# A change to a kernel

A Trainium2 kernel in raw Bass. Each change is traced through the code before it is run; then its result is given, and at the end why.

## The inputs

The reference program's inputs, by name, type and shape:

~~~text
x: float32 [8, 768, 32, 32]
L0_conv_W_qkv: float32 [2304, 768]
L0_conv_W_proj: float32 [768, 768]
L0_conv_b_proj: float32 [768]
L1_conv_offset: float32 [48, 2]
~~~

## The kernel

This version passes the check below. Parts that the changes do not touch are left out, as marked.

~~~python
from contextlib import ExitStack
import concourse.bass as bass
from concourse import mybir
F32 = mybir.dt.float32
F16 = mybir.dt.float16
BF16 = mybir.dt.bfloat16
I32 = mybir.dt.int32
ALU = mybir.AluOpType
ACT = mybir.ActivationFunctionType
AX_X = mybir.AxisListType.X
ABSMAX = bass.bass_isa.ReduceOp.absmax
P = 128
def gn_attention_displace(nc, x, w_qkv, w_proj, b_proj, offset, out):
    B, C, H, W = x.shape
    N = H * W
    CT = C // P
    MT = N // P
    HALF = 512
    NH = 12
    HD = C // NH
    NP = NH // 2
    G = 32
    GC = C // G
    F = offset.shape[0]
    FC = C // F
    FPT = P // FC
    MARGIN = H * W + W
    ROW = N + 2 * MARGIN
    EPS = 1e-5
    KV = 2 * C
    PC = 4 * HD
    UQ = MT // 2
    NU = NP * UQ
    RING = 8
    NA_RING = 3
    H_UP = 64.0
    W_TOP = 16384.0
    V_DOWN = 2.0 ** -19
    RND = 12582912.0
    NT = NP * MT * 2
    PU = 2 * CT
    x_t = x.rearrange("b (t p) h w -> b p t (h w)", p=P)
    out_t = out.rearrange("b (t p) h w -> b p t (h w)", p=P)
    def scratch(name, shape, dt=F32):
        return nc.dram_tensor(name, shape, dt, kind="Internal").ap()
# ... lines 46 to 51 left out
    with ctx:
        def sb(name, shape, dt=F32):
            return ctx.enter_context(nc.sbuf_tensor(name, shape, dt))
        def sem(name):
            return ctx.enter_context(nc.semaphore(name))
# ... lines 57 to 88 left out
        def small(parts, *shape):
            n = 1
            for k in shape:
                n *= k
            v = bt[0:parts, cut_at[0]:cut_at[0] + n]
            cut_at[0] += n
            if len(shape) == 2:
                v = v.rearrange("p (a b) -> p a b", b=shape[1])
            return v
# ... lines 98 to 135 left out
        ps = ctx.enter_context(nc.psum_tensor("ps", [P, 8, HALF], F32))
# ... lines 137 to 139 left out
        D_BANK = 6
# ... lines 141 to 197 left out
        s_r = sem("s_r")
        s_on = sem("s_on")
        s_ohi = sem("s_ohi")
        s_olo = sem("s_olo")
        s_x1in = [sem(f"s_x1in{t}") for t in range(CT)]
        s_xb = sem("s_xb")
# ... lines 204 to 218 left out
        def hold(eng, s):
            eng.sem_inc(s, 1)
        def run(eng, first, body, last):
            first()
            with eng.Fori(0, B - 2) as b:
                body(b, True)
            body(B - 2, False)
            last(B - 1)
        MD = (7, 7, 7, 7, 5, 5)
        ADDS_TO = [0]
        for n in MD:
            ADDS_TO.append(ADDS_TO[-1] + 2 * (n - 1))
        NADD = ADDS_TO[NP]
        def add_count(p, s, m):
            return ADDS_TO[p] + 2 * (max(m, 1) - 1) + s + 1
        def acc_of(p, s):
            return acc[:, (2 * p + s) % NA_RING, :]
        def ring_of(p, s, m):
            return ring[:, ((p * MT + m) * 2 + s) % RING, :]
        def a_count(b, h):
            return b * 48 + 16 * (h // 4 + 1)
        WU = (KV // P + CT) * CT // 3
        WKU = KV // P * CT // 3
        QUARTER = KV // P * C // 4
        def w_unit(u):
            if u < WKU:
                r, k = divmod(u, CT)
                parts = [w[:, k, :].rearrange("p (q two c) -> p q two c", two=2, c=P)[:, r % 2 * 3:r % 2 * 3 + 3, r // 2, :] for w in wkv]
                bank = ps[:, u % 4, 0:3 * P].rearrange("p (q c) -> p q c", c=P)
                return parts, scale[:, 0:1], wkv_nat, k, r, bank
            r, k = divmod(u - WKU, CT)
            parts = [w[:, k, r * 3 * P:(r + 1) * 3 * P].rearrange("p (q c) -> p q c", c=P) for w in wp]
            bank = ps[:, 4 + u % 2, 0:3 * P].rearrange("p (q c) -> p q c", c=P)
            return parts, scale[:, 1:2], wp_nat, k, r, bank
        GCH = 6
        GV = {"x": 3, "y": 1}
        def stats_to_groups(sp, k, b):
            sp.wait_ge(s_stat[k], b + 1)
            sp.dma_start(cs_rows[k].rearrange("(t p) s -> p t s", p=P), mv[k][:, :, :]).then_inc(s_cs[k], 16)
            sp.wait_ge(s_cs[k], b * 16 + 16)
            sp.dma_start(gin[k][:, :, :], cs_rows[k].rearrange("(g c) s -> g c s", c=GC)).then_inc(s_gin[k], 16)
        def stats_out(sp, k, b):
            sp.wait_ge(s_gout[k], b + 1)
            sp.dma_start(gs_rows[k].rearrange("(g c) s -> g c s", c=GC), gout[k][:, :, :]).then_inc(s_gs[k], 16)
        def stats_to_channels(sp, k, b):
            sp.wait_ge(s_gs[k], b * 16 + 16)
            sp.dma_start(rb[k][:, :, :], gs_rows[k].rearrange("(t p) s -> p t s", p=P)).then_inc(s_rb[k], 16)
        def group_var(dve, k, b):
            n = [0]
            def link(ins):
                n[0] += 1
                ins.then_inc(s_gch[k], 1)
                dve.wait_ge(s_gch[k], b * GCH + n[0])
# ... lines 272 to 282 left out
        def group_spread_x(dve, b, up):
            k = "x"
            g = gs[k]
            dve.wait_ge(s_pow[k], b + 1)
            nc.vector.tensor_scalar(gout[k][:, :, 0], gd[k][:, :], 0.0, g[:, 4:5], ALU.mult, ALU.add)
            nc.vector.tensor_scalar(g[:, 5:6], g[:, 1:2], g[:, 4:5], -1.0, ALU.mult, ALU.mult).then_inc(s_gvar[k], 1)
            dve.wait_ge(s_gvar[k], b * GV[k] + 2)
            nc.vector.tensor_scalar(gout[k][:, :, 1], gd[k][:, :], 0.0, g[:, 5:6], ALU.mult, ALU.add).then_inc(s_gvar[k], 1)
            dve.wait_ge(s_gvar[k], b * GV[k] + 3)
            nc.vector.tensor_scalar(gout[k][:, :, :], gout[k][:, :, :], up, None, ALU.mult).then_inc(s_gout[k], 1)
        def group_spread_y(dve, b):
            k = "y"
            g = gs[k]
            nc.vector.tensor_scalar(gout[k][:, :, 1], gd[k][:, :], 0.0, g[:, 1:2], ALU.mult, ALU.add)
            dve.wait_ge(s_pow[k], b + 1)
            nc.vector.tensor_scalar(gout[k][:, :, 0], gd[k][:, :], 0.0, g[:, 4:5], ALU.mult, ALU.add).then_inc(s_gout[k], 1)
        def group_pow(pool, k, b):
            pool.wait_ge(s_gvar[k], b * GV[k] + 1)
            nc.gpsimd.tensor_tensor(gs[k][:, 4:5], gs[k][:, 3:4], mhalf[:, :], ALU.pow).then_inc(s_pow[k], 1)
        @block.sync
        def _(sp):
            def a_write(b, q):
                sp.wait_ge(s_at, b * NP + q + 1)
                sp.dma_start(a_rows[2 * q:2 * q + 2, :].rearrange("h (m n) -> (h m) n", n=P), at[:, :]).then_inc(s_arow, 16)
            def a_broadcast(b, q, later):
                sp.wait_ge(s_arow, (b * NP + q) * 16 + 16)
                if later or q >= 2:
                    hold(sp, s_held_sp)
                    sp.wait_ge(s_exp, b * NT + 2 * MT * (q - 1))
                for h in (2 * q, 2 * q + 1):
                    sp.dma_start(a_sb[:, h % 4, :], a_rows[h:h + 1, :].broadcast_to((P, N))).then_inc(s_a[h % 4], 16)
            def d_rows(b, p):
                sp.wait_ge(s_dsb, b * NP + p + 1)
                for g in range(4):
                    sp.dma_start(dt_sb[32 * g:32 * g + 32, :], d_sb[32 * g:32 * g + 1, :]).then_inc(s_dt, 16)
            def r_write(b, p):
                sp.wait_ge(s_rt, b * NP + p + 1)
                sp.dma_start(r_rows.rearrange("s (a n) -> (s a) n", n=2 * N // P), dt_sb[:, :]).then_inc(s_rrow, 16)
            def r_broadcast(b, p, later):
                sp.wait_ge(s_rrow, (b * NP + p) * 16 + 16)
                if later or p:
                    hold(sp, s_held_sp)
                    sp.wait_ge(s_olo, b * NP + p)
                for s in (0, 1):
                    sp.dma_start(r_t[s * HD:(s + 1) * HD, :],
                                 r_rows[s:s + 1, :].broadcast_to((HD, N))).then_inc(s_r, 16)
# ... lines 329 to 373 left out
            def y_chain(b):
                stats_to_groups(sp, "y", b)
                stats_out(sp, "y", b)
                stats_to_channels(sp, "y", b)
            def body(b, with_next):
                y_chain(b)
                span(b + 1, b, with_next)
            def last(b):
                y_chain(b)
                for t in range(CT):
                    sp.wait_ge(s_gn, b * CT + t + 1)
                    sp.dma_start(shift_rows[t][:, MARGIN:MARGIN + N], tail_g[t]).then_inc(s_gst_tail[t], 16)
                for t in range(CT):
                    sp.wait_ge(s_fin, b * CT + t + 1)
                    sp.dma_start(out_t[b, :, t, :], x1[:, t, :]).then_inc(s_out_last[t], 16)
                for t in range(CT):
                    sp.wait_ge(s_out_last[t], 16)
# ... lines 391 to 393 left out
            def windows(t, dst, s_landed):
                nc.gpsimd.indirect_dma_start(dst, None, shift_rows[t].rearrange("c r -> (c r)").unsqueeze(0),
                                             bass.IndirectOffsetOnAxis(first_i[:, t:t + 1], 1)).then_inc(s_landed, 16)
# ... lines 397 to 439 left out
            def body(b, with_next):
                group_pow(pool, "y", b)
                layer1(b)
                if with_next:
                    group_pow(pool, "x", b + 2)
            def last(b):
                group_pow(pool, "y", b)
                for t in range(CT):
                    pool.wait_ge(s_gst_tail[t], 16)
                    hold(pool, s_held_pool)
                    windows(t, tail_g[t], s_sh_tail[t])
            run(pool, first, body, last)
        @block.scalar
        def _(act):
            def h_first(b, t):
                act.wait_ge(s_hf, b * CT + t + 1)
                nc.scalar.activation(h_sp[:, t, 0, :], y_t[t], ACT.Copy).then_inc(s_hhi, 1)
            def make_h(b):
                act.wait_ge(s_rb["x"], b * 16 + 16)
                act.wait_ge(s_pv, b * (NT // 2))
                act.wait_ge(s_acc, b * NADD)
                for t in range(CT + 1):
                    if t < CT:
                        nc.scalar.activation(y_t[t], x_in[:, t, :], ACT.Identity, bias=rb["x"][:, t, 1:2],
                                             scale=rb["x"][:, t, 0:1]).then_inc(s_hf, 1)
                    if t:
                        h_first(b, t - 1)
            def load_x(b, tiles):
                for t in tiles:
                    act.dma_start(x_in[:, t, :], x_t[b, :, t, :]).then_inc(s_xin[t], 16)
            def v_evict(b, u):
                q, g = divmod(u, UQ)
                act.wait_ge(s_bn, b * NU + u + 1)
                src = ps[:, kv_bank[u % 2], :].rearrange("p (m c) -> p m c", m=2)
                nc.scalar.activation(v_sb[:, q, 2 * g:2 * g + 2, :], src[:, :, 0:P], ACT.Copy, scale=V_DOWN).then_inc(s_vev, 1)
# ... lines 475 to 489 left out
            def d_copy(b, p, later):
                act.wait_ge(s_d, b * NP + p + 1)
                if later or p:
                    act.wait_ge(s_dt, (b * NP + p) * 64)
                nc.scalar.activation(d_sb[:, :], ps[:, D_BANK, :], ACT.Copy).then_inc(s_dsb, 1)
            def add_bias(b, t):
                act.wait_ge(s_x1in[t], b * 16 + 16)
                nc.scalar.activation(x1[:, t, :], x1[:, t, :], ACT.Identity, bias=bias[:, t:t + 1]).then_inc(s_xb, 1)
            def o_first(b, p):
                act.wait_ge(s_on, b * NP + p + 1)
                nc.scalar.activation(o_sp[:, p, 0, :], r_t, ACT.Copy).then_inc(s_ohi, 1)
            def middle_tap(b, t):
                act.wait_ge(s_sh, (b * CT + t + 1) * 16)
                if t:
                    act.wait_ge(s_fin, b * CT + t)
                nc.scalar.activation(t_t, g_t, ACT.Copy, scale=taps[:, t, 1, 1:2]).then_inc(s_tap, 1)
            def phase_a(b, beside=None):
                for u in range(2 * UQ - 1):
                    v_evict(b, u)
                    if beside is not None:
                        beside(u)
# ... lines 511 to 540 left out
            def span_end(b, later):
                d_copy(b, NP - 1, later)
                add_bias(b, CT - 2)
                o_first(b, NP - 1)
                add_bias(b, CT - 1)
            def weight_first(u):
                parts, sc, t, k, r, bank = w_unit(u)
                act.wait_ge(s_wt, u + 1)
                nc.scalar.activation(parts[0], bank, ACT.Copy, scale=sc).then_inc(s_whi, 1)
            def beside_a(u):
                if u == 2:
                    act.wait_ge(s_scale, 2)
                if u >= 2:
                    weight_first(WKU + 2 * (u - 2))
                    weight_first(WKU + 2 * (u - 2) + 1)
            def beside_span(p, m):
                if (p, m) == (0, 0):
                    for w in range(2 * (2 * UQ - 1 - 2), WU - WKU):
                        weight_first(WKU + w)
                if (p, m) == (1, 0):
                    act.wait_ge(s_sub, 1)
                    nc.scalar.activation(taps[:, :, :, :], taps[:, :, :, :], ACT.Exp, scale=-2.0).then_inc(s_tapexp, 1)
# ... lines 563 to 576 left out
            def body(b, with_next):
                span_end(b, True)
                make_h(b + 1)
                phase_a(b + 1)
                span(b + 1, b, with_next)
            def last(b):
                span_end(b, True)
                for t in range(CT):
                    act.wait_ge(s_sh_tail[t], 16)
                    if t >= 2:
                        act.wait_ge(s_fin, b * CT + t - 1)
                    nc.scalar.activation(tail_t[t % 2], tail_g[t], ACT.Copy, scale=taps[:, t, 1, 1:2]).then_inc(s_tap, 1)
            run(act, first, body, last)
        @block.vector
        def _(dve):
            def channel_stats(k, t, j, src):
                nc.vector.bn_stats(bst[k][:, t, j, :], src[:, t, j * HALF:(j + 1) * HALF]).then_inc(s_bst[k], 1)
            def channel_aggregate(k, b):
                dve.wait_ge(s_bst[k], b * PU + PU)
                hold(dve, s_held_dve)
                for t in range(CT):
                    ins = nc.vector.bn_aggr(mv[k][:, t, :], bst[k][:, t, :, :].rearrange("p j s -> p (j s)"))
                ins.then_inc(s_stat[k], 1)
            def x_stats(b, tiles):
                for t in tiles:
                    dve.wait_ge(s_xin[t], b * 16 + 16)
                    for j in (0, 1):
                        channel_stats("x", t, j, x_in)
            def h_second(b, t):
                dve.wait_ge(s_hhi, b * CT + t + 1)
                nc.vector.tensor_tensor(h_sp[:, t, 1, :], y_t[t], h_sp[:, t, 0, :], ALU.subtract).then_inc(s_hlo, 1)
            def kv_stats(b, u):
                q, g = divmod(u, UQ)
                dve.wait_ge(s_kv, b * NU + u + 1)
                for m in (0, 1):
                    for c in range(4):
                        lo = m * 2 * P + c * HD
                        ins = nc.vector.bn_stats(st[:, 2 * g + m, c, :], ps[:, kv_bank[u % 2], lo:lo + HD])
                ins.then_inc(s_bn, 1)
# ... lines 616 to 628 left out
            def k_max(b, q, later):
                dve.wait_ge(s_ktp, b * NP + q + 1)
                if later or q:
                    dve.wait_ge(s_arow, (b * NP + q) * 16)
                nc.vector.tensor_reduce(kmx1[:, :], ps_kt, AX_X, ALU.max).then_inc(s_kch, 1)
                nc.vector.tensor_copy(at[:, :], ps_at).then_inc(s_at, 1)
                dve.wait_ge(s_kch, b * NP + q + 1)
                nc.vector.tensor_scalar(kdiag[:, :], ident[0:2, 0:2], kmx1[:, 0:1], None, ALU.mult).then_inc(s_kdiag, 1)
            def k_scales(b, q):
                dve.wait_ge(s_kmp, b * NP + q + 1)
                nc.vector.tensor_tensor(coef[:, 2 * q:2 * q + 2, :], m2[:, 2:4, :],
                                        ps_km.unsqueeze(2).broadcast_to((P, 2, MT)), ALU.subtract).then_inc(s_cch, 1)
                dve.wait_ge(s_cch, b * NP + q + 1)
                nc.vector.tensor_scalar(coef[:, 2 * q:2 * q + 2, :], coef[:, 2 * q:2 * q + 2, :], var_f8[:, 0:1], 0.0,
                                        ALU.mult, ALU.min).then_inc(s_coef, 1)
# ... lines 644 to 657 left out
            def d_reciprocal(b, p):
                dve.wait_ge(s_dt, (b * NP + p) * 64 + 64)
                nc.vector.reciprocal(dt_sb[:, :], dt_sb[:, :]).then_inc(s_rt, 1)
            def o_normalise(b, p):
                dve.wait_ge(s_r, (b * NP + p) * 32 + 32)
                r2 = r_t.rearrange("p (a n) -> p a n", a=2)
                k = o_bank[p % 2]
                nc.vector.tensor_tensor(r2, ps[:, k:k + 2, :], r2, ALU.mult).then_inc(s_on, 1)
            def o_second(b, p):
                dve.wait_ge(s_ohi, b * NP + p + 1)
                nc.vector.tensor_tensor(o_sp[:, p, 1, :], r_t, o_sp[:, p, 0, :], ALU.subtract).then_inc(s_olo, 1)
            def masks_y(b):
                dve.wait_ge(s_rb["y"], b * 16 + 16)
                nc.vector.tensor_tensor(mask_y[:, :, :], mask[:, :, :], rb["y"][:, :, 0:1].broadcast_to((P, CT, W)),
                                        ALU.mult).then_inc(s_msk, 1)
            def gn(b, t, dst, wait_taps=True):
                if t == 0:
                    dve.wait_ge(s_msk, b + 1)
                elif wait_taps:
                    dve.wait_ge(s_pch, b * 4 * CT + 4 * (t - 1) + 2)
                nc.vector.scalar_tensor_tensor(dst.rearrange("p (y x) -> p y x", x=W),
                                               x1[:, t, :].rearrange("p (y x) -> p y x", x=W), rb["y"][:, t, 1:2],
                                               mask_y[:, t:t + 1, :].broadcast_to((P, H, W)),
                                               ALU.subtract, ALU.mult).then_inc(s_gn, 1)
            def taps_y(b, t, src, mid):
                sh = src.rearrange("p (y x) -> p y x", x=W)
                tp = mid.rearrange("p (y x) -> p y x", x=W)
                ky = taps[:, t, 1, :]
                n = b * 4 * CT + 4 * t
                dve.wait_ge(s_tap, b * CT + t + 1)
                nc.vector.scalar_tensor_tensor(tp[:, 1:H, :], sh[:, 0:H - 1, :], ky[:, 0:1], tp[:, 1:H, :],
                                               ALU.mult, ALU.add).then_inc(s_pch, 1)
                dve.wait_ge(s_pch, n + 1)
                nc.vector.scalar_tensor_tensor(tp[:, 0:H - 1, :], sh[:, 1:H, :], ky[:, 2:3], tp[:, 0:H - 1, :],
                                               ALU.mult, ALU.add).then_inc(s_pch, 1)
# ... lines 693 to 787 left out
                    if u:
                        dve.wait_ge(s_x1, b * PU + u)
                        channel_stats("y", (u - 1) // 2, (u - 1) % 2, x1)
                dve.wait_ge(s_x1, b * PU + PU)
                channel_stats("y", CT - 1, 1, x1)
                channel_aggregate("y", b)
            def first():
                n = [0]
                def link(ins):
                    n[0] += 1
                    ins.then_inc(s_set, 1)
                    dve.wait_ge(s_set, n[0])
                def weights_max(q, dst, src):
                    dve.wait_ge(s_wabs, q + 1)
                    nc.vector.tensor_reduce(dst, src, AX_X, ALU.max).then_inc(s_wmax, 1)
                def weight_second(u):
                    parts, sc, t, kt, r, bank = w_unit(u)
                    dve.wait_ge(s_whi, u + 1)
                    nc.vector.scalar_tensor_tensor(parts[1], bank, sc, parts[0], ALU.mult, ALU.subtract).then_inc(s_wlo, 1)
                def weights_scale(k):
                    dve.wait_ge(s_wall, k + 1)
                    link(nc.vector.tensor_reduce(inv[:, k:k + 1], wmax_all[k], AX_X, ALU.max))
                    link(nc.vector.tensor_scalar(inv[:, k:k + 1], inv[:, k:k + 1], 1e-30, 1.0 / W_TOP, ALU.max, ALU.mult))
                    nc.vector.reciprocal(scale[:, k:k + 1], inv[:, k:k + 1]).then_inc(s_scale, 1)
                    dve.wait_ge(s_scale, k + 1)
                for q in range(4):
                    weights_max(q, wmax[0][:, q:q + 1], wkv_abs[:, q * QUARTER:(q + 1) * QUARTER])
                x_stats(0, range(1))
                weights_scale(0)
                link(nc.vector.tensor_scalar(var_f[:, :], inv[:, 0:1], inv[:, 0:1], 1.0 / ((HD - 1) * H_UP * H_UP), ALU.mult, ALU.mult))
                link(nc.vector.tensor_scalar(var_f8[:, :], var_f[:, :], float(HD) ** -0.5, None, ALU.mult))
                x_stats(0, range(1, CT))
                channel_aggregate("x", 0)
                for u in range(WKU // 2):
                    weight_second(u)
                group_var(dve, "x", 0)
                group_spread_x(dve, 0, H_UP)
                for u in range(WKU // 2, WKU):
                    weight_second(u)
                for t in range(CT):
                    h_second(0, t)
                weights_max(4, wmax[1], wp_abs)
                def displacements():
                    dve.wait_ge(s_small_in, 16 * (1 + CT * FPT))
                    dve.wait_ge(s_const, 4)
                    link(nc.vector.tensor_scalar(offc, offc, 64.0, 4096.0, ALU.mult, ALU.min))
                    link(nc.vector.tensor_scalar(offc, offc, -4096.0, None, ALU.max))
                    link(nc.vector.tensor_scalar(offi, offc, RND, None, ALU.add))
                    link(nc.vector.tensor_scalar(offi, offi, RND, None, ALU.subtract))
                    link(nc.vector.tensor_tensor(offc, offc, offi, ALU.subtract))
                    for j in range(3):
                        link(nc.vector.tensor_scalar(taps[:, :, :, j], offc, float(j - 1), None, ALU.add))
                    nc.vector.tensor_tensor(taps[:, :, :, :], taps[:, :, :, :], taps[:, :, :, :], ALU.mult).then_inc(s_sub, 1)
                def normalise_taps():
                    dve.wait_ge(s_tapexp, 1)
                    for t in range(CT):
                        link(nc.vector.tensor_reduce(tsum[:, t, :], taps[:, t, :, :], AX_X, ALU.add))
                    link(nc.vector.reciprocal(tsum, tsum))
                    for j in range(3):
                        link(nc.vector.tensor_tensor(taps[:, :, :, j], taps[:, :, :, j], tsum, ALU.mult))
                def masks():
                    for t in range(CT):
                        link(nc.vector.tensor_scalar(mask[:, t, :], cols, offi[:, t, 0:1], 0.0, ALU.add, ALU.is_ge))
                        link(nc.vector.tensor_scalar(mask2[:, t, :], cols, offi[:, t, 0:1], float(W - 1), ALU.add, ALU.is_le))
                    link(nc.vector.tensor_tensor(mask[:, :, :], mask[:, :, :], mask2, ALU.mult))
                def window_starts():
                    link(nc.vector.tensor_scalar(offw, offi, float(-W), float(W), ALU.max, ALU.min))
                    link(nc.vector.tensor_scalar(rows, rows, float(ROW), None, ALU.mult))
                    link(nc.vector.scalar_tensor_tensor(first_f, offw[:, :, 1], float(-W), rows, ALU.mult, ALU.add))
                    link(nc.vector.scalar_tensor_tensor(first_f, first_f, float(MARGIN), offw[:, :, 0], ALU.add, ALU.subtract))
                    nc.vector.tensor_copy(first_i[:, :], first_f).then_inc(s_starts, 1)
                def beside_a(u):
                    if u == 1:
                        weights_scale(1)
                        link(nc.vector.tensor_scalar(proj_f[:, :], inv[:, 0:1], inv[:, 1:2], 1.0 / (H_UP * V_DOWN), ALU.mult, ALU.mult))
                    if u >= 2:
                        weight_second(WKU + 2 * (u - 2))
                        weight_second(WKU + 2 * (u - 2) + 1)
                def beside_span(p, m):
                    if (p, m) == (0, 0):
                        for w in range(2 * (2 * UQ - 1 - 2), WU - WKU):
                            weight_second(WKU + w)
                    for at_, stage in (((0, 3), displacements), ((0, 7), window_starts), ((1, 3), normalise_taps), ((1, 7), masks)):
                        if (p, m) == at_:
                            stage()
                phase_a(0, None, beside_a)
                span(0, None, True, beside_span)
                dve.wait_ge(s_starts, 1)
            def body(b, with_next):
                group_end(b, True)
                phase_a(b + 1, b)
                span(b + 1, b, with_next)
            def last(b):
                group_end(b, False)
                group_var(dve, "y", b)
                group_spread_y(dve, b)
                masks_y(b)
                for t in range(CT):
                    gn(b, t, tail_g[t], False)
                for t in range(CT):
                    taps_y(b, t, tail_g[t], tail_t[t % 2])
                    taps_x(b, t, tail_t[t % 2])
            run(dve, first, body, last)
        @block.tensor
        def _(pe):
            def kv_unit(b, u, later):
                q, g = divmod(u, UQ)
                if u >= 2:
                    pe.wait_ge(s_bn, b * NU + u - 1)
                    pe.wait_ge(s_vev, b * NU + u - 1)
                elif later:
                    pe.wait_ge(s_x1, b * PU - 5 + u)
                else:
                    pe.wait_ge(s_wlo, WKU)
                for half in (0, 1):
                    m = 2 * g + half
                    for k in range(CT):
                        if u == 0 and half == 0:
                            pe.wait_ge(s_hlo, b * CT + k + 1)
                        for n, (hp, wpart) in enumerate(((0, 0), (0, 1), (1, 0))):
                            last = nc.tensor.matmul(ps[:, kv_bank[u % 2], half * 2 * P:(half + 1) * 2 * P],
                                                    h_sp[:, k, hp, m * P:(m + 1) * P],
                                                    wkv[wpart][:, k, q * 2 * P:(q + 1) * 2 * P],
                                                    start=(k == 0 and n == 0), stop=(k == CT - 1 and n == 2))
                last.then_inc(s_kv, 1)
            def k_transpose(b, q):
                pe.wait_ge(s_kmx, b * NP + q + 1)
                nc.tensor.transpose(ps_at, av[:, :, :].rearrange("p s m -> p (s m)"), ident[:, :])
                nc.tensor.transpose(ps_kt, kmx[:, :], ident[:, :]).then_inc(s_ktp, 1)
            def k_spread(b, q):
                pe.wait_ge(s_kdiag, b * NP + q + 1)
                nc.tensor.matmul(ps_km, ones[0:2, :], kdiag[:, :], start=True, stop=True).then_inc(s_kmp, 1)
            def denominators(tiles, start, stop):
                for j in (0, 1):
                    for s in (0, 1):
                        g = 2 * s + j
                        last = nc.tensor.matmul(ps[32 * g:32 * g + 32, D_BANK, :], ones[:, 0:32],
                                                tiles[s][:, j * HALF:(j + 1) * HALF], start=start, stop=stop)
                return last
            def weigh(b, p, m, later):
                if m == 0:
                    if p == 0 and later:
                        pe.wait_ge(s_x1, b * PU)
                    if p == 1 and later:
                        pe.wait_ge(s_on, b * NP)
                    if p == 1 and not later:
                        pe.wait_ge(s_wlo, WU)
                    if p >= 2:
                        pe.wait_ge(s_on, b * NP + p - 1)
                pe.wait_ge(s_exp, b * NT + (p * MT + m) * 2 + 2)
                for j in (0, 1):
                    for s in (0, 1):
                        last = nc.tensor.matmul(
                            ps[s * HD:(s + 1) * HD, o_bank[p % 2] + j, :],
                            v_sb[:, p, m, s * HD:(s + 1) * HD],
                            ring_of(p, s, m)[:, j * HALF:(j + 1) * HALF],
                            start=(m == 0), stop=(m == MT - 1))
                if m >= MD[p]:
                    if m == MD[p] and (later or p):
                        pe.wait_ge(s_dsb, b * NP + p)
                    last = denominators([ring_of(p, s, m) for s in (0, 1)], m == MD[p], False)
                last.then_inc(s_pv, 1)
            def project(b, u, ks):
                t, j = divmod(u, 2)
                for k in ks:
                    for n, (wpart, op) in enumerate(((0, 0), (1, 0), (0, 1))):
                        last = nc.tensor.matmul(ps[:, pj_bank[u % 6], :], wp[wpart][:, k, t * P:(t + 1) * P],
                                                o_sp[:, k, op, j * HALF:(j + 1) * HALF],
                                                start=(k == 0 and n == 0), stop=(k == CT - 1 and n == 2))
                if k == CT - 1:
                    last.then_inc(s_pj, 1)
            def phase_a(b, later, beside=None):
                for u in range(2 * UQ):
                    kv_unit(b, u, later)
                    if beside is not None:
                        beside(u)
                    if u == UQ:
                        k_transpose(b, 0)
                    if u == UQ + 1:
                        k_spread(b, 0)
            def span(b, later):
                for p in range(NP):
                    nxt = (p + 2) * UQ
                    for m in range(MT):
                        if m in (0, 4) and p <= 3:
                            kv_unit(b, nxt + m // 2, later)
                            kv_unit(b, nxt + m // 2 + 1, later)
                        if m == 0 and p <= 4:
                            k_transpose(b, p + 1)
                        weigh(b, p, m, later)
                        if m == 2 and p <= 4:
                            k_spread(b, p + 1)
                        if p == NP - 1 and m in (3, 5):
                            if m == 3:
                                pe.wait_ge(s_vev, b * NU + NU)
                                pe.wait_ge(s_olo, b * NP + NP - 2)
                            project(b, (m - 3) // 2, range(CT - 2))
                    pe.wait_ge(s_acc, b * NADD + ADDS_TO[p + 1])
                    denominators([acc_of(p, s) for s in (0, 1)], False, True).then_inc(s_d, 1)
            def phase_c(b):
                pe.wait_ge(s_olo, b * NP + NP - 1)
                for u in (0, 1):
                    project(b, u, [CT - 2])
                for u in range(2, 6):
                    if u == 5:
                        pe.wait_ge(s_dsb, b * NP + NP)
                    project(b, u, range(CT - 1))
                pe.wait_ge(s_olo, b * NP + NP)
                for u in range(6):
                    project(b, u, [CT - 1])
                for u in range(6, PU):
                    pe.wait_ge(s_x1, b * PU + u - 5)
                    project(b, u, range(CT))
            def transpose_weights(u):
                parts, sc, nat, k, r, bank = w_unit(u)
                for q in range(3):
                    last = nc.tensor.transpose(bank[:, q, :], nat[:, 3 * r + q, k * P:(k + 1) * P], ident[:, :])
                last.then_inc(s_wt, 1)
            def beside_a(u):
                if u >= 2:
                    for w in (2 * (u - 2), 2 * (u - 2) + 1):
                        if w == 0:
                            pe.wait_ge(s_wp_in, 16)
                        if w >= 2:
                            pe.wait_ge(s_wlo, WKU + w - 1)
                        transpose_weights(WKU + w)
            def first():
                pe.wait_ge(s_ident, 2)
                for u in range(WKU):
                    if u % (WKU // 4) == 0:
                        pe.wait_ge(s_wkv_in[u // (WKU // 4)], 16)
                    if u >= 4:
                        pe.wait_ge(s_wlo, u - 3)
                    transpose_weights(u)
                pe.wait_ge(s_const, 4)
                phase_a(0, False, beside_a)
                span(0, False)
            def body(b, with_next):
                phase_c(b)
                phase_a(b + 1, True)
                span(b + 1, True)
            def last(b):
                phase_c(b)
            run(pe, first, body, last)
_INS = ["x", "L0_conv_W_qkv", "L0_conv_W_proj", "L0_conv_b_proj", "L1_conv_offset"]
def kernel(**inputs):
    import numpy as np
    import concourse.bacc as bacc
    from concourse.bass_utils import run_bass_kernel_spmd
    nc = bacc.Bacc("TRN2", target_bir_lowering=False, num_devices=1)
    arrays, args = {}, []
    for name in _INS:
        a = np.ascontiguousarray(inputs[name])
        arrays[f"in_{name}"] = a
        args.append(nc.dram_tensor(f"in_{name}", a.shape, mybir.dt.from_np(a.dtype), kind="ExternalInput").ap())
    y = nc.dram_tensor("out", inputs["x"].shape, F32, kind="ExternalOutput").ap()
    gn_attention_displace(nc, *args, y)
    r = run_bass_kernel_spmd(nc, [arrays], core_ids=[0])
    return r.results[0]["out"]
~~~

## The check

Each version is built for the chip and then run in the instruction-level simulator with its race detector on. The run must end, and the outputs must be finite and agree with the reference within bounds. A version can fail by a data race, a semaphore race, a deadlock, NaN or inf, wrong values, a read of memory that it has not written, or a refusal by the build. The simulator fills memory that was never written with NaN and refuses most reads of bytes that still belong to an earlier tile.

## Change 1, to the kernel above

~~~diff
--- before.py
+++ after.py
@@ -985,13 +985,14 @@
                     pe.wait_ge(s_acc, b * NADD + ADDS_TO[p + 1])
                     denominators([acc_of(p, s) for s in (0, 1)], False, True).then_inc(s_d, 1)
             def phase_c(b):
-                pe.wait_ge(s_olo, b * NP + NP - 1)
-                for u in (0, 1):
-                    project(b, u, [CT - 2])
+                pe.wait_ge(s_on, b * NP + NP - 1)
                 for u in range(2, 6):
                     if u == 5:
                         pe.wait_ge(s_dsb, b * NP + NP)
-                    project(b, u, range(CT - 1))
+                    project(b, u, range(CT - 2))
+                pe.wait_ge(s_olo, b * NP + NP - 1)
+                for u in range(6):
+                    project(b, u, [CT - 2])
                 pe.wait_ge(s_olo, b * NP + NP)
                 for u in range(6):
                     project(b, u, [CT - 1])
~~~

### Trace

1. The diff, in order.
 - At the head of `phase_c`, the wait `s_olo >= b*NP+NP-1` becomes `s_on >= b*NP+NP-1`, and `project(b, u, [CT - 2])` for units 0 and 1 leaves this place.
 - Units 2..5 project `range(CT - 2)` instead of `range(CT - 1)`. The `s_dsb` wait at u == 5 stays.
 - A wait `s_olo >= b*NP+NP-1` is added after them, then `project(b, u, [CT - 2])` for all of units 0..5.
 - The tail for `[CT - 1]` is unchanged. The buffers are `o_sp`, `wp` and the banks `pj_bank[0..5]`.

2. Numbers. With C = 768, CT = 6, NH = 12, NP = 6 and PU = 12, `CT - 2` is 4. For b = 0 the waits now run `s_on` 5, `s_dsb` 6 (at u = 5), `s_olo` 5, `s_olo` 6. For b = 1 they are 11, 12, 11, 12.

3. Are the accumulation groups still whole? Units 0 and 1 take k = 0..3 in `span` at p = 5, m = 3 and 5, since `(m - 3) // 2` gives 0 and 1. They then take k = 4 and k = 5. Units 2..5 take k = 0..3, then 4, then 5. Each unit meets `start=(k == 0 and n == 0)` once and `stop` once, at k = 5, n = 2. No (unit, k) pair is lost or doubled, and the order of sums within a unit is the old one.

4. Does `s_pj` still count right? `if k == CT - 1` tests the last k of the call. `range(4)` leaves k = 3 and `[4]` leaves k = 4, so neither increments. The final loop gives six increments in the order 0..5, as before.

5. Who writes `o_sp[:, 0..3]` before the early reads of units 2..5? `o_first` writes the high part and `o_second` the low part; `o_second` waits `s_ohi` and then increments `s_olo`. In `span`, PE has passed `pe.wait_ge(s_olo, b * NP + NP - 2)`, value 4 for b = 0, which covers p = 0..3 in both parts. The new range stops at k = 3, so that line closes the read. Index 4 is read only after `s_olo >= 5`, index 5 only after 6.

6. Which banks do units 2..5 overwrite with their `start`? The list `pj_bank` is left out. The waits show its users: units 0 and 1 follow `s_vev >= b*NU+NU`, which fits the kv banks. `weigh` at p = 0 waits `s_x1 >= b*PU`, so the even output banks are shared with projection. At p = 1 of a later batch it waits `s_on`, not `s_x1`, so the odd ones appear not to be. The D bank fits u = 5 by its `s_dsb` wait, leaving the bank of the small transposes as a likely sixth.

7. Are the even output banks free? Their last reader is `o_normalise(b, 4)`, whose `tensor_tensor` reads `ps[:, k:k + 2, :]` and carries `.then_inc(s_on, 1)`. It is the fifth increment of the batch, exactly the new wait's value. The following `o_first` and `o_second` read `r_t` and `o_sp`, not PSUM, so the old wait's remaining two links guarded no bank read. The increment sits on the reading instruction, which the Trainium skill's PSUM page says fires on completion.

8. Could the bank of `ps_at`, `ps_kt`, `ps_km` lose its protection? `k_scales(b, 5)` reads `ps_km`, and DVE waits `s_cch` for it. `k_max` copies `ps_at` and signals `s_at`, which SP needs before the a-rows are written and broadcast. The `exps` lines are left out, but `weigh(b, 5, m)` waits `s_exp` for pair 5, which needs those coefficients and rows. That ordering precedes `phase_c` and does not use the removed wait.

9. Bank 6: `d_copy(b, 5)` reads it and increments `s_dsb`; u = 5 still waits `b*NP+NP`. Unit 5's start cannot precede it.

10. Can the new order of waits deadlock? `s_on` 5 is a precondition of `s_olo` 5, via `o_first` (waits `s_on`) and `o_second`. `s_dsb` 6 needs `s_d` from the last denominators, issued before `phase_c`, and the `s_dt` count 5*64 of pair 4. The old code likewise reached `s_dsb` 6 with no `s_pj` sent in between. No increment moves behind a wait that needs it.

11. Is the `s_on` wait ambiguous? Increments come from DVE alone. `o_normalise(b, 5)` needs `s_r`, whose broadcast waits `s_olo >= b*NP+5`, so the sixth comes well after the fifth. PE's own sequence of `s_on` values 4, 5, 6 rises.

12. Last batch: `last(b)` calls the same `phase_c`, with the same counts. Units 6..11 keep their `s_x1` waits.

13. Weighing: no fault follows. The riskiest new access is the start of units 2..4 in the former output banks under the weaker wait; `.then_inc(s_on, 1)` on the reader of those banks closes it. `o_sp` is closed by the `s_olo` wait in `span`. The bank list is unseen, which leaves a small doubt. The forecast is a pass.

Verdict before the run: it passes the check (chance of passing: 94 in 100).

### Result

The version passed the check. It also gave the right result on a Trainium2 chip.

## Why change 1 passed

A near version failed with a data race:

~~~text
PsumBankConflict: PSUM bank conflict (core 0): PE WRITE(ps) and the earlier DVE READ(ps) both use PSUM bank 2, partitions 0-31, and nothing orders them: the earlier instruction is DVE instruction #458 and engine PE is only synchronized with DVE instructions through #457.
Prior Instruction I-3407 : DVE TensorTensor wait:S[s_r]>=160 out=[dt.float32@bt_set+3072:[[6144, 128], [1, 1024]]] in=[dt.float32@ps_set+1024:[[4096, 128], [1, 1024]], dt.float32@bt_set+3072:[[6144, 128], [1, 1024]]] op=AluOpType.mult  update:S[s_on]++1
[cut]
~~~

From that version to this one:

~~~diff
--- before.py
+++ after.py
@@ -986,4 +986,5 @@
                     denominators([acc_of(p, s) for s in (0, 1)], False, True).then_inc(s_d, 1)
             def phase_c(b):
+                pe.wait_ge(s_on, b * NP + NP - 1)
                 for u in range(2, 6):
                     if u == 5:
~~~

At `phase_c`'s head the old `s_olo` wait, value 5 for b = 0, also kept PE behind `o_normalise(b, 4)`. The change moves that wait below units 2..5, whose k = 0 matmuls overwrite PSUM with `start=True`. What keeps this right is the added `pe.wait_ge(s_on, b * NP + NP - 1)`.

The near version lacked only that line. Its message names a DVE read waiting `s_r>=160`; `(b * NP + p) * 32 + 32` gives 160 at b = 0, p = 4. The operand at `ps_set+1024`, 1024 elements long, covers banks 2 and 3 at 512 fp32 each. This reader, #458, increments `s_on`, while PE was synchronized only through #457. The preceding `weigh` at p = 5 asks only `s_on >= 4`, and `s_olo >= 4` from `span` is also too early. The PE write into bank 2 is likely the start of a unit in 2..5; the message does not name the unit. With the added wait at 5, the increment of #458 itself must arrive.

Both parts of `o_sp` for k = 0..3 are covered by the `s_olo >= b*NP + NP - 2` wait in `span`; k = 4 follows the moved wait. The rule is the Trainium skill's PSUM page and the message: two engines may not use one bank and quadrant unordered. This version also gave the right result on the chip.

The trace in hindsight. Step 7 decided it: it found `o_normalise(b, 4)` as the last reader and matched its fifth `s_on` increment to the wait. One detail of step 13 is loose: it puts the starts of units 2..4 in the former output banks, but `o_normalise(b, 4)` reads only two banks and the three open groups need three different banks, so at most two of them start there, as step 6 had it. Step 6 rested on the left-out `pj_bank`, and placed the banks by inference; the near message settles that bank 2, in the p = 4 output pair, is rewritten by PE with only that wait to order it. The sixth bank in step 6 remains a guess, as the message does not show it. Step 8 leaned on the left-out `exps`; the pass shows no conflict there in the simulator run, but does not print the ordering.

To carry over. When a semaphore wait is moved later to let matmuls start earlier, check both what the matmuls read and which PSUM banks their first write reuses; a wait that covers the last bank reader, such as one on its own increment, must stay ahead of that write.
